# A change to a kernel

A Trainium2 kernel in Tile for eight cores. Each change is traced through the code before it is run; then its result is given, and at the end why.

## The inputs

From the reference program:

~~~python
kernel_name = 'mk_hybrid_d1_jaxref_r8_0cd0e3'
~~~

The reference program's inputs, by name, type and shape, before any split over the cores:

~~~text
L0_attn_a_x: bfloat16 [4, 512, 128]
L0_attn_a_proj_w: bfloat16 [2, 128, 512]
L0_attn_a_proj_b: bfloat16 [2, 512]
L0_attn_a_reto_w: bfloat16 [2, 128, 128]
L0_attn_a_reto_b: bfloat16 [2, 128]
L0_attn_a_ln1_g: bfloat16 [2, 128]
L0_attn_a_ln1_b: bfloat16 [2, 128]
L0_attn_a_ln2_g: bfloat16 [2, 128]
L0_attn_a_ln2_b: bfloat16 [2, 128]
L0_attn_a_ffn1_w: bfloat16 [2, 128, 512]
L0_attn_a_ffn1_b: bfloat16 [2, 512]
L0_attn_a_ffn2_w: bfloat16 [2, 512, 128]
L0_attn_a_ffn2_b: bfloat16 [2, 128]
L0_attn_a_lnf_g: bfloat16 [128]
L0_attn_a_lnf_b: bfloat16 [128]
L0_attn_b_Wq: bfloat16 [16, 128, 8]
L0_attn_b_Wk: bfloat16 [16, 128, 8]
L0_attn_b_Wv: bfloat16 [16, 128, 8]
L0_attn_b_Wo: bfloat16 [128, 128]
L0_attn_b_bo: bfloat16 [128]
L0_ffn_gate_w: bfloat16 [128, 8]
L0_ffn_w1: bfloat16 [8, 128, 512]
L0_ffn_w3: bfloat16 [8, 128, 512]
L0_ffn_w2: bfloat16 [8, 512, 128]
~~~

## The kernel

This version passes the check below.

~~~python
import numpy as np
import ml_dtypes
from concourse import mybir
import concourse.bass as bass
AF = mybir.ActivationFunctionType
ALU = mybir.AluOpType
AX = mybir.AxisListType
F32 = mybir.dt.float32
BF = mybir.dt.bfloat16
HF = mybir.dt.float16
NEG = -1e30
EPS = 1e-5
def input_shard_spec():
    return {"L0_attn_a_x": (("core_a", "core_b"), None, None)}
def _tables():
    gamma = np.float32(1.0) - np.float32(2.0) ** (-5.0 - np.arange(16, dtype=np.float32))
    g = np.repeat(gamma.astype(np.float64), 8)
    hd = np.arange(128)
    r = np.arange(128)
    var = ((hd[:, None] % 32) // 8 == np.arange(4)[None, :]).astype(np.float64)
    block = (hd[:, None] // 8 == hd[None, :] // 8).astype(np.float64)
    ident = np.eye(128)
    tri = (r[None, :] >= r[:, None]).astype(np.float64)
    onesexp = np.broadcast_to((np.arange(32)[None, :] // 8 == np.arange(4)[:, None]).astype(np.float64).reshape(1, 128), (128, 128))
    wvmask = np.broadcast_to(var.T.reshape(1, 512), (128, 512))
    cb = np.concatenate([ident, tri, block, onesexp, wvmask], axis=1)
    pb, pf = [], []
    for half in (0, 1):
        oA, pA, oB, pB = half, 1 - half, 3 - half, 2 + half
        fA, fB = float(half == 1), float(half == 0)
        pos = lambda c: c * 128 + r
        tq = np.stack([g[:, None] ** pos(c)[None, :] for c in (oA, oB)], 1).reshape(128, 256)
        tk = np.stack([g[:, None] ** -pos(c)[None, :].astype(float) for c in (oA, oB)], 1).reshape(128, 1, 256)
        tk = (tk * var[:, :, None]).reshape(128, 1024)
        tkn = np.stack([s * g[None, :] ** -pos(c)[:, None].astype(float) for c, s in ((oA, 1), (pA, 1), (oB, 1), (pB, fB))], 1).reshape(128, 512)
        sc = np.stack([np.full(128, fA), np.full(128, fB)], 1)
        aug = np.zeros((128, 5))
        aug[9::32, 0] = -60000.0
        aug[10::32, 1] = -60000.0
        aug[8::32, 2:5] = 1.0
        aug[9::32, 3] = 60000.0 * (half == 0)
        aug[10::32, 4] = 60000.0 * (half == 1)
        pf.append(np.concatenate([tq, tk, tkn, aug, sc], axis=1))
        causal_n = np.where(r[None, :] <= r[:, None], 0.0, NEG)
        causal_t = causal_n.T
        pb.append(np.concatenate([causal_n, causal_t, block * fA], axis=1))
    return (cb.astype(ml_dtypes.bfloat16), np.stack(pb).astype(ml_dtypes.bfloat16), np.stack(pf).astype(np.float32))
def kernel(tc, ins, outs):
    nc = tc.nc
    V, S, T, G, SP = nc.vector, nc.scalar, nc.tensor, nc.gpsimd, nc.sync
    out = outs[0]
    I = {k.replace("L0_attn_a_", "a_").replace("L0_attn_b_", "b_").replace("L0_ffn_", "f_"): v for k, v in ins.items()}
    cb_np, pb_np, pf_np = _tables()
    cb_d, pb_d, pf_d = nc.inline_tensor(cb_np, "cb"), nc.inline_tensor(pb_np, "pb"), nc.inline_tensor(pf_np, "pf")
    pid = nc.partition_id()
    half = pid % 2
    peer = (pid // 2) * 2 + (1 - half)
    groups = [list(range(8))]
    with (
        tc.sbuf_pool(name="const", bufs=1) as cp,
        tc.sbuf_pool(name="work", bufs=2) as wp,
        tc.psum_pool(name="pbig", bufs=3) as pbig,
        tc.psum_pool(name="psm", bufs=2) as psm,
    ):
        def big():
            return pbig.tile([128, 1024], F32, name="big", tag="big")
        def small():
            return psm.tile([128, 512], F32, name="sm", tag="sm")
        def smallb():
            return psm.tile([128, 512], BF, name="smb", tag="sm")
        def smallh():
            return psm.tile([128, 512], HF, name="smh", tag="sm")
        def load(shape, dt, src, name, eng=SP):
            t = cp.tile(shape, dt, name=name)
            eng.dma_start(out=t[:], in_=src)
            return t
        x0 = cp.tile([128, 4, 128], BF, name="x0")
        xd = I["a_x"][0]
        for s, off in enumerate((half, 1 - half, 3 - half, half + 2)):
            SP.dma_start(out=x0[:, s, :], in_=xd[bass.ds(off * 128, 128), :])
        cb = load(list(cb_np.shape), BF, cb_d[:, :], "cbt", S)
        vec = cp.tile([16, 128], BF, name="vec")
        for k, nm in enumerate(("a_ln1_g", "a_ln1_b", "a_ln2_g", "a_ln2_b")):
            S.dma_start(out=vec[2 * k:2 * k + 2, :], in_=I[nm][:, :])
        S.dma_start(out=vec[8:16, :], in_=I["a_proj_b"][:, :].rearrange("l (c d) -> (l c) d", c=4))
        pw = load([128, 2, 512], BF, I["a_proj_w"][:, :, :].rearrange("l d f -> d l f"), "pw")
        pf = load([128, pf_np.shape[2]], F32, pf_d[bass.ds(half, 1), :, :].rearrange("o p f -> p (o f)"), "pft")
        pb = load([128, pb_np.shape[2]], BF, pb_d[bass.ds(half, 1), :, :].rearrange("o p f -> p (o f)"), "pbt")
        brow = {}
        for nm, w in (("a_proj_b", 512), ("a_reto_b", 128), ("a_ffn1_b", 512), ("a_ffn2_b", 128)):
            t = cp.tile([1, 2, w], BF, name=nm + "row")
            SP.dma_start(out=t[:], in_=I[nm][:, :].unsqueeze(0))
            brow[nm] = t
        rw = load([128, 2, 128], BF, I["a_reto_w"][:, :, :].rearrange("l d f -> d l f"), "rw")
        f1 = load([128, 2, 512], BF, I["a_ffn1_w"][:, :, :].rearrange("l d f -> d l f"), "f1")
        f2 = load([128, 2, 4, 128], BF, I["a_ffn2_w"][:, :, :].rearrange("l (p c) d -> p l c d", c=4), "f2")
        lnf = cp.tile([128, 2, 128], BF, name="lnf")
        SP.dma_start(out=lnf[:, 0, :], in_=I["a_lnf_g"][:].unsqueeze(0).broadcast_to([128, 128]))
        SP.dma_start(out=lnf[:, 1, :], in_=I["a_lnf_b"][:].unsqueeze(0).broadcast_to([128, 128]))
        gwb = load([128, 8], BF, I["f_gate_w"][:, :], "gwb")
        w1 = load([128, 8, 512], BF, I["f_w1"][:, :, :].rearrange("e d f -> d e f"), "w1")
        w3 = load([128, 8, 512], BF, I["f_w3"][:, :, :].rearrange("e d f -> d e f"), "w3")
        w2 = load([128, 8, 4, 128], BF, I["f_w2"][:, :, :].rearrange("e (p c) d -> p e c d", c=4), "w2")
        wqkv = cp.tile([128, 3, 16, 8], BF, name="wqkv")
        for k, nm in enumerate(("b_Wq", "b_Wk", "b_Wv")):
            SP.dma_start(out=wqkv[:, k, :, :], in_=I[nm][:, :, :].rearrange("h d k -> d h k"))
        wo = load([128, 128], BF, I["b_Wo"][:, :], "wo")
        bo = load([1, 128], BF, I["b_bo"][:].unsqueeze(0), "bo")
        identb, tri, block = cb[:, 0:128], cb[:, 128:256], cb[:, 256:384]
        idh = cp.tile([128, 128], HF, name="idh")
        V.tensor_copy(idh[:], identb)
        ident = idh[:]
        onesexp = cb[:, 384:512].rearrange("p (i c) -> p i c", i=4)
        wvmask = cb[:, 512:1024].rearrange("p (i c) -> p i c", i=4)
        tq = pf[:, 0:256]
        tk = pf[:, 256:1280].rearrange("p (i n) -> p i n", i=4)
        tkn = pf[:, 1280:1792].rearrange("p (s c) -> p s c", s=4)
        aug = lambda c: pf[:, 1792 + c:1793 + c]
        fA, fB = pf[:, 1797:1798], pf[:, 1798:1799]
        mN, mT = pb[:, 0:128], pb[:, 128:256]
        blockA = pb[:, 256:384]
        ones = cp.tile([1, 512], BF, name="ones")
        V.memset(ones[:], 1.0)
        vt = smallb()
        T.transpose(vt[:, 0:16], vec[:], identb[0:16, 0:16])
        vT = cp.tile([128, 16], F32, name="vT")
        V.tensor_copy(vT[:], vt[:, 0:16])
        hb = cp.tile([128, 2], F32, name="hb")
        V.tensor_scalar(hb[:], vT[:, 8:16].rearrange("p (l c) -> p l c", l=2)[:, :, 3], 0.5, None, ALU.mult)
        wvx = cp.tile([128, 3, 4, 128], BF, name="wvx")
        bvx = cp.tile([1, 2, 4, 128], BF, name="bvx")
        for l in range(2):
            V.tensor_tensor(wvx[:, l], pw[:, l, 256:384].unsqueeze(1).broadcast_to([128, 4, 128]), wvmask, ALU.mult)
            V.tensor_tensor(bvx[:, l], brow["a_proj_b"][:, l, 256:384].unsqueeze(1).broadcast_to([1, 4, 128]), wvmask[0:1], ALU.mult)
        mhalf = cp.tile([128, 4], F32, name="mhalf")
        V.memset(mhalf[:], -0.5)
        def rsqrt(o, v, n):
            ve = wp.tile([128, n], F32, name="ve%d" % n, tag="ve")
            V.tensor_scalar(ve[:], v, EPS, None, ALU.add)
            G.tensor_tensor(o, ve[:], mhalf[:, 0:n], ALU.pow)
        def ln_stats(x, n, tag):
            st = wp.tile([128, n, 6], F32, name="st" + tag, tag="st")
            mv = wp.tile([128, n, 2], F32, name="mv" + tag, tag="mv")
            for t in range(n):
                V.bn_stats(st[:, t, :], x[:, t, :])
            for t in range(n):
                V.bn_aggr(mv[:, t, :], st[:, t, :])
            rs = wp.tile([128, n], F32, name="rs" + tag, tag="rs")
            rsqrt(rs[:], mv[:, :, 1], n)
            return mv, rs
        def normalize(x, mv, rs, n, dt, tag):
            xh = wp.tile([128, n, 128], dt, name="xh" + tag, tag="xh" + str(dt))
            for t in range(n):
                V.tensor_scalar(xh[:, t, :], x[:, t, :], mv[:, t, 0:1], rs[:, t:t + 1], ALU.subtract, ALU.mult)
            return xh
        mv, rs = ln_stats(x0, 4, "0")
        xr = cp.tile([128, 2, 128], F32, name="xr")
        for t in range(2):
            V.tensor_scalar(xr[:, t, :], x0[:, 2 * t, :], mv[:, 2 * t, 0:1], rs[:, 2 * t:2 * t + 1], ALU.subtract, ALU.mult)
        vr = wp.tile([128, 4], F32, name="vr")
        V.tensor_tensor(vr[:], mv[:, :, 1], rs[:], ALU.mult)
        V.tensor_tensor(vr[:], vr[:], rs[:], ALU.mult)
        rsqrt(vr[:], vr[:], 4)
        V.tensor_tensor(vr[:], vr[:], rs[:], ALU.mult)
        xh = normalize(x0, mv, vr, 4, HF, "l0")
        ubuf = cp.tile([128, 2, 128], BF, name="ubuf")
        uall = cp.tile([128, 8, 256], BF, name="uall")
        for l in range(2):
            nt = 4 if l == 0 else 2
            if l == 1:
                mv, rs = ln_stats(xr, 2, "a1")
                xh = normalize(xr, mv, rs, 2, HF, "a1")
            pt = smallh()
            for t in range(nt):
                T.transpose(pt[:, t * 128:(t + 1) * 128], xh[:, t, :], ident)
            xT = wp.tile([128, nt, 128], HF, name="xT%d" % l)
            V.tensor_scalar(xT[:], pt[:, 0:nt * 128].rearrange("p (t n) -> p t n", t=nt), vT[:, l:l + 1], vT[:, 2 + l:3 + l], ALU.mult, ALU.add)
            own = [0, 2] if l == 0 else [0, 1]
            xo_ap = xT[:, 0::2, :] if l == 0 else xT[:]
            pbias = lambda c: vT[:, 8 + 4 * l + c:9 + 4 * l + c]
            qk = big()
            T.matmul(qk[:, 0:256], lhsT=pw[:, l, 0:128], rhs=xo_ap, start=True, stop=True)
            T.matmul(qk[:, 512:768], lhsT=pw[:, l, 128:256], rhs=xo_ap, start=True, stop=True)
            T.matmul(qk[:, 256:512], lhsT=pw[:, l, 384:512], rhs=xo_ap, start=True, stop=True)
            qT = wp.tile([128, 256], BF, name="qT")
            V.scalar_tensor_tensor(qT[:], qk[:, 0:256], pbias(0), tq, ALU.add, ALU.mult)
            kx = wp.tile([128, 4, 256], BF, name="kx")
            V.scalar_tensor_tensor(kx[:], qk[:, 512:768].unsqueeze(1).broadcast_to([128, 4, 256]), pbias(1), tk, ALU.add, ALU.mult)
            xob = wp.tile([128, 256], HF, name="xob")
            S.activation(xob[:], qk[:, 256:512], AF.Identity, bias=pbias(3))
            th = wp.tile([128, 256], HF, name="th")
            S.activation(th[:], qk[:, 256:512], AF.Tanh, bias=hb[:, l:l + 1], scale=0.5)
            gt = wp.tile([128, 256], HF, name="gt")
            V.scalar_tensor_tensor(gt[:], th[:], 1.0, xob[:], ALU.add, ALU.mult)
            kn = wp.tile([128, nt, 128], BF, name="kn%d" % l)
            vn = wp.tile([128, nt, 128], HF, name="vn%d" % l)
            for t in range(nt):
                if l == 0 and t == 2:
                    continue
                pk = small()
                T.matmul(pk[:, 0:256], lhsT=xT[:, t, :], rhs=pw[:, l, 128:384], start=True, stop=False)
                T.matmul(pk[:, 0:256], lhsT=ones[:, 0:128], rhs=brow["a_proj_b"][:, l, 128:384], start=False, stop=True)
                slot = t if l == 0 else 2 * t
                V.tensor_tensor(kn[:, t, :], pk[:, 0:128], tkn[:, slot, :], ALU.mult)
                S.copy(vn[:, t, :], pk[:, 128:256])
            vx = wp.tile([128, 2, 4, 128], HF, name="vx")
            for t in range(2):
                pv = small()
                T.matmul(pv[:], lhsT=xT[:, own[t], :], rhs=wvx[:, l], start=True, stop=False)
                T.matmul(pv[:], lhsT=ones[:, 0:128], rhs=bvx[:, l], start=False, stop=True)
                S.copy(vx[:, t], pv[:].rearrange("p (i c) -> p i c", i=4))
            sA = wp.tile([128, 128], BF, name="sA")
            sB = wp.tile([128, 128], BF, name="sB")
            if l == 0:
                pu = small()
                T.matmul(pu[:, 0:128], lhsT=kn[:, 1, :], rhs=vn[:, 1, :], start=True, stop=True)
                T.matmul(pu[:, 128:256], lhsT=kn[:, 0, :], rhs=vn[:, 0, :], start=True, stop=False)
                T.matmul(pu[:, 128:256], lhsT=kn[:, 1, :], rhs=vn[:, 1, :], start=False, stop=False)
                T.matmul(pu[:, 128:256], lhsT=kn[:, 3, :], rhs=vn[:, 3, :], start=False, stop=True)
                V.tensor_tensor(sA[:], pu[:, 0:128], blockA, ALU.mult)
                V.tensor_tensor(sB[:], pu[:, 128:256], block, ALU.mult)
            else:
                pu = small()
                for t in range(2):
                    T.matmul(pu[:, t * 128:(t + 1) * 128], lhsT=kn[:, t, :], rhs=vn[:, t, :], start=True, stop=True)
                V.tensor_tensor(ubuf[:], pu[:, 0:256].rearrange("p (t c) -> p t c", t=2), block.unsqueeze(1).broadcast_to([128, 2, 128]), ALU.mult)
                with tc.collective(replica_groups=groups, shared_outs=[uall[:]], sems=1, stream="u") as cc:
                    (recv,) = cc.sems
                    n = cc.remote_dma_broadcast_einops(uall[:], ubuf[:].rearrange("p t c -> p (t c)"), remote_sem=recv, repeat="R p f -> S p R f")
                    cc.wait_inc(recv, n, acquire=[uall[:]])
            scT = wp.tile([128, 2, 4, 4, 128], HF, name="scT")
            for t in range(2):
                for jp in range(2):
                    ps = big()
                    for i in range(4):
                        for jj in range(2):
                            j = 2 * jp + jj
                            T.matmul(ps[:, jj * 512 + i * 128: jj * 512 + (i + 1) * 128], lhsT=kx[32 * j:32 * j + 32, i, t * 128:(t + 1) * 128], rhs=qT[32 * j:32 * j + 32, t * 128:(t + 1) * 128], start=True, stop=True)
                    V.tensor_tensor(scT[:, t, 2 * jp:2 * jp + 2].rearrange("p j i n -> p (j i) n"), ps[:].rearrange("p (a n) -> p a n", n=128), tri.unsqueeze(1).broadcast_to([128, 8, 128]), ALU.mult)
            ret = small()
            for t in range(2):
                for i in range(4):
                    for j in range(4):
                        T.matmul(ret[32 * j:32 * j + 32, t * 128:(t + 1) * 128], lhsT=vx[:, t, i, 32 * j:32 * j + 32], rhs=scT[:, t, j, i, :], start=(t == 0 and i == 0), stop=False, skip_group_check=True, tile_position=(0, 32 * j))
            if l == 1:
                rB = wp.tile([128, 256], BF, name="rB")
                V.tensor_copy(rB[:], uall[:, bass.ds(peer, 1), :].rearrange("p o f -> p (o f)"))
                V.tensor_scalar(sA[:], rB[:, 0:128], fA, None, ALU.mult)
                V.tensor_tensor(sB[:], rB[:, 0:128], ubuf[:, 0, :], ALU.add)
                V.scalar_tensor_tensor(sB[:], rB[:, 128:256], fB, sB[:], ALU.mult, ALU.add)
            T.matmul(ret[:, 0:128], lhsT=sA[:], rhs=qT[:, 0:128], start=False, stop=True, skip_group_check=True)
            T.matmul(ret[:, 128:256], lhsT=sB[:], rhs=qT[:, 128:256], start=False, stop=True, skip_group_check=True)
            gd = wp.tile([128, 256], HF, name="gd")
            V.scalar_tensor_tensor(gd[:], ret[:, 0:256], 0.5, gt[:], ALU.mult, ALU.mult)
            po = small()
            for t in range(2):
                T.matmul(po[:, t * 128:(t + 1) * 128], lhsT=gd[:, t * 128:(t + 1) * 128], rhs=rw[:, l, :], start=True, stop=False)
                T.matmul(po[:, t * 128:(t + 1) * 128], lhsT=ones[:, 0:128], rhs=brow["a_reto_b"][:, l, :], start=False, stop=True)
            V.tensor_tensor(xr[:], po[:, 0:256].rearrange("p (t c) -> p t c", t=2), xr[:], ALU.add)
            mv, rs = ln_stats(xr, 2, "f%d" % l)
            xh2 = normalize(xr, mv, rs, 2, HF, "f%d" % l)
            pt = smallh()
            for t in range(2):
                T.transpose(pt[:, t * 128:(t + 1) * 128], xh2[:, t, :], ident)
            xT2 = wp.tile([128, 256], HF, name="xT2")
            V.tensor_scalar(xT2[:], pt[:, 0:256], vT[:, 4 + l:5 + l], vT[:, 6 + l:7 + l], ALU.mult, ALU.add)
            hh = wp.tile([128, 4, 256], HF, name="hh")
            f1v = f1[:, l, :].rearrange("p (q c) -> p c q", c=4)
            b1v = brow["a_ffn1_b"][:, l, :].rearrange("p (q c) -> p c q", c=4)
            ph = big()
            for c in range(4):
                T.matmul(ph[:, c * 256:(c + 1) * 256], lhsT=f1v[:, c, :], rhs=xT2[:], start=True, stop=False)
                T.matmul(ph[:, c * 256:(c + 1) * 256], lhsT=b1v[:, c, :], rhs=ones[:, 0:256], start=False, stop=True)
                if c % 2 == 1:
                    S.activation(hh[:, c - 1:c + 1, :], ph[:, (c - 1) * 256:(c + 1) * 256].rearrange("p (c n) -> p c n", c=2), AF.Gelu)
            pf2 = small()
            for t in range(2):
                for c in range(4):
                    T.matmul(pf2[:, t * 128:(t + 1) * 128], lhsT=hh[:, c, t * 128:(t + 1) * 128], rhs=f2[:, l, c, :], start=(c == 0), stop=False)
                T.matmul(pf2[:, t * 128:(t + 1) * 128], lhsT=ones[:, 0:128], rhs=brow["a_ffn2_b"][:, l, :], start=False, stop=True)
            V.tensor_tensor(xr[:], pf2[:, 0:256].rearrange("p (t c) -> p t c", t=2), xr[:], ALU.add)
        mv, rs = ln_stats(xr, 2, "lf")
        xhf = normalize(xr, mv, rs, 2, F32, "lf")
        x1 = cp.tile([128, 2, 128], F32, name="x1")
        V.tensor_tensor(xhf[:], xhf[:], lnf[:, 0:1, :].broadcast_to([128, 2, 128]), ALU.mult)
        V.tensor_tensor(xhf[:], xhf[:], lnf[:, 1:2, :].broadcast_to([128, 2, 128]), ALU.add)
        V.tensor_tensor(x1[:], xhf[:], x0[:, 0::2, :], ALU.add)
        def moe(x, odt, nm):
            mv, rs = ln_stats(x, 2, nm)
            xh = normalize(x, mv, rs, 2, HF, nm)
            pt = smallh()
            for t in range(2):
                T.transpose(pt[:, t * 128:(t + 1) * 128], xh[:, t, :], ident)
            xT = wp.tile([128, 256], HF, name="xTm")
            V.tensor_copy(xT[:], pt[:, 0:256])
            pl = small()
            for t in range(2):
                T.matmul(pl[:, t * 8:(t + 1) * 8], lhsT=xT[:, t * 128:(t + 1) * 128], rhs=gwb[:], start=True, stop=True)
            lg = wp.tile([128, 2, 8], F32, name="lg")
            V.tensor_copy(lg[:], pl[:, 0:16].rearrange("p (t e) -> p t e", t=2))
            mx = wp.tile([128, 2, 8], F32, name="mx")
            for t in range(2):
                V.max(out=mx[:, t, :], in_=lg[:, t, :])
            sm = wp.tile([128, 2], F32, name="smid")
            V.tensor_tensor(sm[:], mx[:, :, 0], mx[:, :, 1], ALU.add)
            df = wp.tile([128, 2, 8], F32, name="df")
            for t in range(2):
                V.tensor_scalar(df[:, t, :], lg[:, t, :], 2.0, sm[:, t:t + 1], ALU.mult, ALU.subtract)
            tg = wp.tile([128, 2, 8], F32, name="tg")
            S.activation(tg[:], df[:], AF.Tanh, scale=0.5)
            ge = wp.tile([128, 2, 8], F32, name="ge")
            for t in range(2):
                V.tensor_scalar(ge[:, t, :], lg[:, t, :], mx[:, t, 1:2], None, ALU.is_ge)
            gate = wp.tile([128, 2, 8], HF, name="gate")
            V.scalar_tensor_tensor(gate[:].rearrange("p t e -> p (t e)"), tg[:].rearrange("p t e -> p (t e)"), 1.0, ge[:].rearrange("p t e -> p (t e)"), ALU.add, ALU.mult)
            xg = wp.tile([128, 8, 256], HF, name="xg")
            acc = small()
            def gates(q):
                pg = big()
                for e4 in range(4):
                    e = 4 * q + e4
                    for t in range(2):
                        T.matmul(pg[:, e4 * 256 + t * 128: e4 * 256 + (t + 1) * 128], lhsT=gate[:, t, e:e + 1].broadcast_to([128, 128]), rhs=ident, start=True, stop=True)
                V.tensor_tensor(xg[:, 4 * q:4 * q + 4, :], pg[:].rearrange("p (e n) -> p e n", e=4), xT[:].unsqueeze(1).broadcast_to([128, 4, 256]), ALU.mult)
            def up(e, w, rhs):
                p = big()
                wv = w[:, e, :].rearrange("p (q c) -> p c q", c=4)
                for c in range(4):
                    T.matmul(p[:, c * 256:(c + 1) * 256], lhsT=wv[:, c, :], rhs=rhs, start=True, stop=True)
                return p
            sil = wp.tile([128, 8, 1024], HF, name="sil", bufs=1)
            hs = wp.tile([128, 8, 4, 256], HF, name="hs", bufs=1)
            def silu(e):
                a = up(e, w1, xT[:])
                S.activation(sil[:, e, :], a[:], AF.Silu)
            def down(e):
                for t in range(2):
                    for c in range(4):
                        T.matmul(acc[:, t * 128:(t + 1) * 128], lhsT=hs[:, e, c, t * 128:(t + 1) * 128], rhs=w2[:, e, c, :], start=(e == 0 and t == 0 and c == 0), stop=(e == 7 and c == 3), skip_group_check=True)
            silu(0)
            silu(1)
            gates(0)
            gates(1)
            for e in range(8):
                b = up(e, w3, xg[:, e, :])
                V.tensor_tensor(hs[:, e].rearrange("p c n -> p (c n)"), b[:], sil[:, e, :], ALU.mult)
                if e + 2 < 8:
                    silu(e + 2)
                if e > 0:
                    down(e - 1)
            down(7)
            xo = cp.tile([128, 2, 128], odt, name="xo" + nm)
            V.scalar_tensor_tensor(xo[:].rearrange("p t c -> p (t c)"), acc[:, 0:256], 0.5, x[:].rearrange("p t c -> p (t c)"), ALU.mult, ALU.add)
            return xo
        x2 = moe(x1, F32, "m0")
        V.tensor_tensor(wvx[:, 2], wqkv[:, 2].rearrange("p h k -> p (h k)").unsqueeze(1).broadcast_to([128, 4, 128]), wvmask, ALU.mult)
        wx = cp.tile([128, 2, 4, 128], BF, name="wx")
        G.memset(wx[:], 0.0)
        for k in range(2):
            for i in range(4):
                G.tensor_copy(wx[:, k, i].rearrange("p (j c) -> p j c", j=4)[:, :, 0:8], wqkv[:, k].rearrange("p (j i) d -> p i j d", i=4)[:, i])
        pwo = smallb()
        T.transpose(pwo[:, 0:128], wo[:], identb)
        woT = cp.tile([128, 128], BF, name="woT")
        V.tensor_copy(woT[:], pwo[:, 0:128])
        mv, rs = ln_stats(x2, 2, "at")
        xh = normalize(x2, mv, rs, 2, HF, "at")
        pt = smallh()
        for t in range(2):
            T.transpose(pt[:, t * 128:(t + 1) * 128], xh[:, t, :], ident)
        xTo = cp.tile([128, 2, 128], HF, name="xTo")
        V.tensor_copy(xTo[:], pt[:, 0:256].rearrange("p (t n) -> p t n", t=2))
        xall = cp.tile([128, 8, 256], HF, name="xall")
        with tc.collective(replica_groups=groups, shared_outs=[xall[:]], sems=1, stream="x") as cc:
            (recv,) = cc.sems
            n = cc.remote_dma_broadcast_einops(xall[:], xTo[:].rearrange("p t n -> p (t n)"), remote_sem=recv, repeat="R p f -> S p R f")
            cc.wait_inc(recv, n, acquire=[xall[:]])
        xTp = cp.tile([128, 2, 128], HF, name="xTp")
        qx = cp.tile([128, 4, 2, 128], HF, name="qx")
        qx2 = cp.tile([128, 4, 2, 128], HF, name="qx2")
        kx = cp.tile([128, 4, 4, 128], HF, name="kxb")
        vx = cp.tile([128, 4, 4, 128], HF, name="vxb")
        nmx = cp.tile([128, 2, 4, 128], HF, name="nmx")
        V.memset(nmx[:], 0.0)
        def proj(w, src):
            p = big()
            for i in range(4):
                T.matmul(p[:, i * 256:(i + 1) * 256], lhsT=wx[:, w, i], rhs=src[:], start=True, stop=True)
            return p[:].rearrange("p (i t n) -> p i t n", i=4, t=2)
        def vproj(src, o):
            for t in range(2):
                pv = small()
                T.matmul(pv[:], lhsT=src[:, t, :], rhs=wvx[:, 2], start=True, stop=True)
                V.tensor_copy(vx[:, 2 * t + o], pv[:].rearrange("p (i c) -> p i c", i=4))
        p = proj(0, xTo)
        for t in range(2):
            V.tensor_scalar(qx[:, :, t, :], p[:, :, t, :], aug(t), None, ALU.add)
        p = proj(1, xTo)
        S.activation(kx[:, :, 0::2, :], p, AF.Identity, bias=aug(2))
        vproj(xTo, 0)
        V.tensor_copy(xTp[:].rearrange("p t n -> p (t n)"), xall[:, bass.ds(peer, 1), :].rearrange("p o f -> p (o f)"))
        p = proj(1, xTp)
        for t in range(2):
            S.activation(kx[:, :, 2 * t + 1, :], p[:, :, t, :], AF.Identity, bias=aug(3 + t))
        vproj(xTp, 1)
        nd = small()
        first = [True] * 4
        grp = [(0, (0, 1)), (0, (2, 3))] + [(1, (i,)) for i in range(4)]
        def pass1(g):
            t, il = grp[g]
            nb = 2 + 2 * t
            W = nb * 128
            for jp in range(2):
                ps = big()
                for ii, i in enumerate(il):
                    for jj in range(2):
                        j = 2 * jp + jj
                        o = jj * 512 + ii * W
                        T.matmul(ps[:, o:o + W], lhsT=qx[32 * j:32 * j + 32, i, t, :], rhs=kx[32 * j:32 * j + 32, i, 0:nb, :], start=(ii == 0), stop=False, skip_group_check=True)
                for jj in range(2):
                    for ii in range(len(il)):
                        o = jj * 512 + (ii + 1) * W
                        T.matmul(ps[:, o - 256:o - 128], lhsT=identb, rhs=mN, start=False, stop=True, skip_group_check=True)
                V.tensor_reduce(nmx[:, t, il[0]:il[-1] + 1, 64 * jp + 8:64 * jp + 64:32].rearrange("p i j -> p j i"), ps[:].rearrange("p (j i n) -> p j i n", j=2, n=W), AX.X, ALU.max, negate=True)
        def pass2(g):
            t, il = grp[g]
            nb = 2 + 2 * t
            W = nb * 128
            pq = small()
            for ii, i in enumerate(il):
                T.matmul(pq[:, ii * 128:(ii + 1) * 128], lhsT=wx[:, 0, i], rhs=xTo[:, t, :], start=True, stop=False)
                T.matmul(pq[:, ii * 128:(ii + 1) * 128], lhsT=nmx[:, t, i, :], rhs=ident, start=False, stop=True)
            S.activation(qx2[:, il[0]:il[-1] + 1, t, :], pq[:, 0:128 * len(il)].rearrange("p (i n) -> p i n", n=128), AF.Identity, bias=aug(t))
            pT = wp.tile([128, 4, len(il), W], HF, name="pT%d" % t, tag="pT", bufs=3)
            for jp in range(2):
                ps = big()
                for ii, i in enumerate(il):
                    for b in range(nb):
                        for jj in range(2):
                            j = 2 * jp + jj
                            o = jj * 512 + ii * W + b * 128
                            T.matmul(ps[:, o:o + 128], lhsT=kx[32 * j:32 * j + 32, i, b, :], rhs=qx2[32 * j:32 * j + 32, i, t, :], start=(ii == 0 and b == 0), stop=False, skip_group_check=True)
                for jj in range(2):
                    for ii in range(len(il)):
                        o = jj * 512 + (ii + 1) * W
                        T.matmul(ps[:, o - 256:o - 128], lhsT=identb, rhs=mT, start=False, stop=True, skip_group_check=True)
                S.activation(pT[:, 2 * jp:2 * jp + 2], ps[:].rearrange("p (j i n) -> p j i n", j=2, n=W), AF.Exp, scale=float(1.0 / np.sqrt(8.0)))
            return pT
        def av(g, pT):
            t, il = grp[g]
            nb = 2 + 2 * t
            for ii, i in enumerate(il):
                for b in range(nb):
                    for j in range(4):
                        T.matmul(nd[32 * j:32 * j + 32, t * 128:(t + 1) * 128], lhsT=vx[:, b, i, 32 * j:32 * j + 32], rhs=pT[:, j, ii, b * 128:(b + 1) * 128], start=first[j], stop=False, skip_group_check=True, tile_position=(0, 32 * j))
                        first[j] = False
                    for j in range(4):
                        T.matmul(nd[32 * j:32 * j + 32, 256 + t * 128:256 + (t + 1) * 128], lhsT=onesexp[:, i, :], rhs=pT[:, j, ii, b * 128:(b + 1) * 128], start=False, stop=(t == 1 and i == 3 and b == nb - 1), skip_group_check=True, tile_position=(0, 32 * j))
        pTs = {}
        for g in range(8):
            if g < 6:
                pass1(g)
            if 1 <= g <= 6:
                pTs[g - 1] = pass2(g - 1)
            if g >= 2:
                av(g - 2, pTs[g - 2])
        rc = wp.tile([128, 256], F32, name="rc")
        V.reciprocal(rc[:], nd[:, 256:512])
        ao = wp.tile([128, 256], HF, name="ao")
        V.tensor_tensor(ao[:], nd[:, 0:256], rc[:], ALU.mult)
        po = small()
        for t in range(2):
            T.matmul(po[:, t * 128:(t + 1) * 128], lhsT=ao[:, t * 128:(t + 1) * 128], rhs=woT[:], start=True, stop=False)
            T.matmul(po[:, t * 128:(t + 1) * 128], lhsT=ones[:, 0:128], rhs=bo[:], start=False, stop=True)
        x3 = cp.tile([128, 2, 128], F32, name="x3")
        V.tensor_tensor(x3[:], po[:, 0:256].rearrange("p (t c) -> p t c", t=2), x2[:], ALU.add)
        x4 = moe(x3, BF, "m1")
        oall = cp.tile([128, 8, 256], BF, name="oall")
        with tc.collective(replica_groups=groups, shared_outs=[oall[:]], sems=1, stream="o") as cc:
            (recv,) = cc.sems
            n = cc.remote_dma_broadcast_einops(oall[:], x4[:].rearrange("p t n -> p (t n)"), remote_sem=recv, repeat="R p f -> S p R f")
            cc.wait_inc(recv, n, acquire=[oall[:]])
        ov = oall[:].rearrange("p (b h) (t d) -> p b h t d", h=2, t=2)
        od = out[:, :, :].rearrange("b (c p) d -> p b c d", p=128)
        for h in range(2):
            SP.dma_start(out=od[:, :, h, :], in_=ov[:, :, h, 0, :])
            S.dma_start(out=od[:, :, 3 - h, :], in_=ov[:, :, h, 1, :])
~~~

## The check

Each version is built for the chip and then run in the instruction-level simulator with its race detector on. The run must end, and the outputs must be finite and agree with the reference within bounds. A version can fail by a data race, a semaphore race, a deadlock, NaN or inf, wrong values, a read of memory that it has not written, or a refusal by the build. The simulator fills memory that was never written with NaN and refuses most reads of bytes that still belong to an earlier tile. Tile gives a tile its slot at its first write; tiles of one tag take their slots in the order in which the code first writes them, while other ready work may be reordered; a deadlock over slots is found when the kernel is built.

## Change 1, to the kernel above

~~~diff
--- before.py
+++ after.py
@@ -392,82 +392,123 @@
                 pv = small()
                 T.matmul(pv[:], lhsT=src[:, t, :], rhs=wvx[:, 2], start=True, stop=True)
                 V.tensor_copy(vx[:, 2 * t + o], pv[:].rearrange("p (i c) -> p i c", i=4))
-        p = proj(0, xTo)
-        for t in range(2):
-            V.tensor_scalar(qx[:, :, t, :], p[:, :, t, :], aug(t), None, ALU.add)
-        p = proj(1, xTo)
-        S.activation(kx[:, :, 0::2, :], p, AF.Identity, bias=aug(2))
-        vproj(xTo, 0)
-        V.tensor_copy(xTp[:].rearrange("p t n -> p (t n)"), xall[:, bass.ds(peer, 1), :].rearrange("p o f -> p (o f)"))
-        p = proj(1, xTp)
-        for t in range(2):
-            S.activation(kx[:, :, 2 * t + 1, :], p[:, :, t, :], AF.Identity, bias=aug(3 + t))
-        vproj(xTp, 1)
-        nd = small()
+        nd = None
         first = [True] * 4
         grp = [(0, (0, 1)), (0, (2, 3))] + [(1, (i,)) for i in range(4)]
-        def pass1(g):
+        rc = wp.tile([128, 256], F32, name="rc")
+        ao = wp.tile([128, 256], HF, name="ao")
+        pTs = {}
+        def p1mm(g, jp):
             t, il = grp[g]
             nb = 2 + 2 * t
             W = nb * 128
-            for jp in range(2):
-                ps = big()
-                for ii, i in enumerate(il):
-                    for jj in range(2):
-                        j = 2 * jp + jj
-                        o = jj * 512 + ii * W
-                        T.matmul(ps[:, o:o + W], lhsT=qx[32 * j:32 * j + 32, i, t, :], rhs=kx[32 * j:32 * j + 32, i, 0:nb, :], start=(ii == 0), stop=False, skip_group_check=True)
+            ps = big()
+            ops = []
+            for ii, i in enumerate(il):
+                for jj in range(2):
+                    j = 2 * jp + jj
+                    o = jj * 512 + ii * W
+                    ops.append(lambda o=o, j=j, i=i, ii=ii: T.matmul(ps[:, o:o + W], lhsT=qx[32 * j:32 * j + 32, i, t, :], rhs=kx[32 * j:32 * j + 32, i, 0:nb, :], start=(ii == 0), stop=False, skip_group_check=True))
+            def fin():
                 for jj in range(2):
                     for ii in range(len(il)):
                         o = jj * 512 + (ii + 1) * W
                         T.matmul(ps[:, o - 256:o - 128], lhsT=identb, rhs=mN, start=False, stop=True, skip_group_check=True)
                 V.tensor_reduce(nmx[:, t, il[0]:il[-1] + 1, 64 * jp + 8:64 * jp + 64:32].rearrange("p i j -> p j i"), ps[:].rearrange("p (j i n) -> p j i n", j=2, n=W), AX.X, ALU.max, negate=True)
-        def pass2(g):
+            return ops, fin
+        def q2(g):
             t, il = grp[g]
-            nb = 2 + 2 * t
-            W = nb * 128
             pq = small()
             for ii, i in enumerate(il):
                 T.matmul(pq[:, ii * 128:(ii + 1) * 128], lhsT=wx[:, 0, i], rhs=xTo[:, t, :], start=True, stop=False)
                 T.matmul(pq[:, ii * 128:(ii + 1) * 128], lhsT=nmx[:, t, i, :], rhs=ident, start=False, stop=True)
             S.activation(qx2[:, il[0]:il[-1] + 1, t, :], pq[:, 0:128 * len(il)].rearrange("p (i n) -> p i n", n=128), AF.Identity, bias=aug(t))
-            pT = wp.tile([128, 4, len(il), W], HF, name="pT%d" % t, tag="pT", bufs=3)
-            for jp in range(2):
-                ps = big()
-                for ii, i in enumerate(il):
-                    for b in range(nb):
-                        for jj in range(2):
-                            j = 2 * jp + jj
-                            o = jj * 512 + ii * W + b * 128
-                            T.matmul(ps[:, o:o + 128], lhsT=kx[32 * j:32 * j + 32, i, b, :], rhs=qx2[32 * j:32 * j + 32, i, t, :], start=(ii == 0 and b == 0), stop=False, skip_group_check=True)
+        def p2mm(g, jp):
+            t, il = grp[g]
+            nb = 2 + 2 * t
+            W = nb * 128
+            if jp == 0:
+                pTs[g] = wp.tile([128, 4, len(il), W], HF, name="pT%d" % t, tag="pT", bufs=3)
+            pT = pTs[g]
+            ps = big()
+            ops = []
+            for ii, i in enumerate(il):
+                for b in range(nb):
+                    for jj in range(2):
+                        j = 2 * jp + jj
+                        o = jj * 512 + ii * W + b * 128
+                        ops.append(lambda o=o, j=j, i=i, b=b, ii=ii: T.matmul(ps[:, o:o + 128], lhsT=kx[32 * j:32 * j + 32, i, b, :], rhs=qx2[32 * j:32 * j + 32, i, t, :], start=(ii == 0 and b == 0), stop=False, skip_group_check=True))
+            def fin():
                 for jj in range(2):
                     for ii in range(len(il)):
                         o = jj * 512 + (ii + 1) * W
                         T.matmul(ps[:, o - 256:o - 128], lhsT=identb, rhs=mT, start=False, stop=True, skip_group_check=True)
                 S.activation(pT[:, 2 * jp:2 * jp + 2], ps[:].rearrange("p (j i n) -> p j i n", j=2, n=W), AF.Exp, scale=float(1.0 / np.sqrt(8.0)))
-            return pT
-        def av(g, pT):
+            return ops, fin
+        def both(a, b):
+            (o1, f1_), (o2, f2_) = a, b
+            n = max(len(o1), len(o2)) // 2
+            for k in range(n):
+                for o in (o1, o2):
+                    for f in o[2 * k:2 * k + 2]:
+                        f()
+            f2_()
+            f1_()
+        def one(a):
+            for f in a[0]:
+                f()
+            a[1]()
+        def av(g):
             t, il = grp[g]
+            pT = pTs[g]
             nb = 2 + 2 * t
-            for ii, i in enumerate(il):
-                for b in range(nb):
+            order = [b for b in range(nb) if b != nb - 2] + [nb - 2]
+            for b in order:
+                for ii, i in enumerate(il):
                     for j in range(4):
                         T.matmul(nd[32 * j:32 * j + 32, t * 128:(t + 1) * 128], lhsT=vx[:, b, i, 32 * j:32 * j + 32], rhs=pT[:, j, ii, b * 128:(b + 1) * 128], start=first[j], stop=False, skip_group_check=True, tile_position=(0, 32 * j))
                         first[j] = False
                     for j in range(4):
-                        T.matmul(nd[32 * j:32 * j + 32, 256 + t * 128:256 + (t + 1) * 128], lhsT=onesexp[:, i, :], rhs=pT[:, j, ii, b * 128:(b + 1) * 128], start=False, stop=(t == 1 and i == 3 and b == nb - 1), skip_group_check=True, tile_position=(0, 32 * j))
-        pTs = {}
-        for g in range(8):
-            if g < 6:
-                pass1(g)
-            if 1 <= g <= 6:
-                pTs[g - 1] = pass2(g - 1)
-            if g >= 2:
-                av(g - 2, pTs[g - 2])
-        rc = wp.tile([128, 256], F32, name="rc")
-        V.reciprocal(rc[:], nd[:, 256:512])
-        ao = wp.tile([128, 256], HF, name="ao")
-        V.tensor_tensor(ao[:], nd[:, 0:256], rc[:], ALU.mult)
+                        T.matmul(nd[32 * j:32 * j + 32, 256 + t * 128:256 + (t + 1) * 128], lhsT=onesexp[:, i, :], rhs=pT[:, j, ii, b * 128:(b + 1) * 128], start=False, stop=(t == 1 and i == 3 and b == order[-1]), skip_group_check=True, tile_position=(0, 32 * j))
+        def norm(t):
+            c = slice(t * 128, (t + 1) * 128)
+            V.reciprocal(rc[:, c], nd[:, 256 + t * 128:384 + t * 128])
+            V.tensor_tensor(ao[:, c], nd[:, c], rc[:, c], ALU.mult)
+        ET = mybir.EngineType
+        with tc.manual_schedule(engines={ET.PE, ET.DVE, ET.Activation}):
+            p = proj(0, xTo)
+            for t in range(2):
+                V.tensor_scalar(qx[:, :, t, :], p[:, :, t, :], aug(t), None, ALU.add)
+            p = proj(1, xTo)
+            S.activation(kx[:, :, 0::2, :], p, AF.Identity, bias=aug(2))
+            vproj(xTo, 0)
+            V.tensor_copy(xTp[:].rearrange("p t n -> p (t n)"), xall[:, bass.ds(peer, 1), :].rearrange("p o f -> p (o f)"))
+            p = proj(1, xTp)
+            S.activation(kx[:, :, 1, :], p[:, :, 0, :], AF.Identity, bias=aug(3))
+            one(p1mm(0, 0))
+            one(p1mm(0, 1))
+            S.activation(kx[:, :, 3, :], p[:, :, 1, :], AF.Identity, bias=aug(4))
+            one(p1mm(1, 0))
+            vproj(xTp, 1)
+            q2(0)
+            nd = small()
+            for g in range(6):
+                if g < 5:
+                    both(p2mm(g, 0), p1mm(g + 1, 1))
+                else:
+                    one(p2mm(g, 0))
+                if g < 4:
+                    both(p2mm(g, 1), p1mm(g + 2, 0))
+                else:
+                    one(p2mm(g, 1))
+                if g > 0:
+                    av(g - 1)
+                if g < 5:
+                    q2(g + 1)
+                if g == 3:
+                    norm(0)
+            av(5)
+            norm(1)
         po = small()
         for t in range(2):
             T.matmul(po[:, t * 128:(t + 1) * 128], lhsT=ao[:, t * 128:(t + 1) * 128], rhs=woT[:], start=True, stop=False)
~~~

### Trace

1. The diff, in order.
 - The straight-line `proj`/`vproj` calls are deleted and come back at the end, inside `tc.manual_schedule(engines={ET.PE, ET.DVE, ET.Activation})`.
 - `nd = small()` becomes `nd = None`, assigned after `q2(0)` (tag `sm`, 2 slots of one bank).
 - `rc`, `ao` (SBUF, `wp`) are named earlier.
 - `pass1` becomes `p1mm(g, jp)`, returning deferred matmuls and a `fin`.
 - `pass2` splits into `q2(g)` and `p2mm(g, jp)`.
 - `both` interleaves two lists, and `one` runs one.
 - `av` reads `pTs[g]`, swaps its loops and puts block `nb - 2` last.
 - `norm(t)` normalizes one half of `nd`, with `norm(0)` at `g == 3`.
 - The driver loop is rewritten.

2. Closures. Do the deferred lambdas see stale loop variables? `lambda o=o, j=j, i=i, ii=ii` freezes the loop variables, and `p2mm` freezes `b` too. `ps`, `t`, `nb`, `W` and `pT` are locals of one call and are not reassigned. `nd` is a late-bound local of `kernel`; the first `av` runs at g=1, after `nd = small()`. Names resolve.

3. Coverage of `both`. For g=0, `p2mm(0,0)` has 2·2·2 = 8 matmuls and `p1mm(1,1)` has 2·2 = 4; n = 4, slices 0:2, 2:4, 4:6, 6:8 exhaust both lists. For g=2, lengths are 8 (1·4·2) and 2; again n = 4. Nothing is dropped. `f2_()` then `f1_()` add the masks after all score matmuls.

4. `kx` blocks before reads. Slots 0 and 2 come from `kx[:, :, 0::2, :]`, slot 1 from the `aug(3)` activation, slot 3 from `aug(4)`. `p1mm(0,0)` and `p1mm(0,1)` have t=0, nb=2 and read `kx[..., 0:2, :]`: slots 0 and 1, both written earlier in the code. Slot 3 is first read at t=1, in `p1mm(2,0)` during g=0, after its activation. `vx` slots 1 and 3 come from `vproj(xTp, 1)`, before any `av`. `xTp` is copied from `xall` after the collective's `acquire`, as its own tile before `proj(1, xTp)`.

5. `nmx` before `q2`. `q2(0)` follows `p1mm(0,0)` and `p1mm(0,1)`. `q2(1)` needs `p1mm(1,0)` (prologue) and `p1mm(1,1)` (g=0). `q2(2)` needs `p1mm(2,0)` (g=0 second pair) and `p1mm(2,1)` (g=1 first pair). `q2(5)` at g=4 needs `p1mm(5,0)` (g=3) and `p1mm(5,1)` (g=4). All twelve halves occur: jp=1 for 1..5 at g=0..4, jp=0 for 2..5 at g=0..3, plus three in the prologue. `p2mm(g, ·)` reads `qx2`, written by the preceding `q2(g)`. The other `nmx` columns hold the memset's zeros.

6. Slots of `big` under in-order engines. Could PE wait for a slot whose last reader lies behind that same write? Prologue: proj 0, proj 1 and proj xTp take three slots. `p1mm(0,0)` needs proj 0's slot, freed by earlier DVE adds; `p1mm(0,1)` needs another, freed by the earlier ACT write of `kx` 0 and 2. The xTp projection lives until `aug(4)`, but only one score tile is live beside it in code order. In the loop a `both` holds two tiles, and their `fin` readers stand before the next pair. At most two of three must be live, so no cycle forms.

7. Slots of `sm`. First writes: four `pv`, pq0, pq1 (end of g=0), `nd` (`av(0)` at g=1), pq2, and so on. `nd = small()` stands before pq1 but takes nothing until `av(0)`. By then pq0's reader, the ACT `qx2` write, is earlier, so a slot frees. Afterwards `nd` holds one and pq2..pq5 rotate through the other, each read right after. `po` comes later. No deadlock.

8. `pT`, 3 buffers. 4·2·256 = 4·1·512 elements, the same size. `p2mm(g,0)` writes pT g while pT g−1 awaits `av(g-1)` in that iteration. Two are live; three suffice.

9. Row tiles and banks. `both` mixes row groups: at g=0 `p2mm(0,0)` uses j = 0,1 and `p1mm(1,1)` uses j = 2,3. Could two row tiles meet in one bank? That is the collision the Trainium skill's PSUM page warns of. Output offset is `jj * 512`, so each j has its own bank of 512 fp32, and the two `ps` tiles are distinct. Four row tiles, four banks. Within a bank the list keeps one j. The mask matmul has K=128 and occupies all row groups, so it is not a row tile disjoint from them. The mixing closes on disjoint banks.

10. Written bits in `ps`. For t=0, ii=0 uses start=True at columns 0:256; ii=1 uses start=False at 256:512, where bits are cleared, so it overwrites. For `p2mm` only (ii=0, b=0) starts. The mask hits o−256:o−128: block 0 of 2, or block 2 of 4, the own block as before. PE issue order within a bank is kept.

11. `nd` accumulation and order. `first[j]` starts each 32-partition quadrant once, at group 0, b=1. The bank bits there clear, and later columns overwrite then add. At t=0 order is [1, 0], at t=1 [0, 1, 3, 2]; every block appears once. For numerator and denominator the sums only reorder. The stop uses `order[-1]`, the last one.

12. `norm(0)` in the middle. At g=3 groups 0 and 1, the t=0 ones, finished at g=1 and g=2; columns 0:128 and 256:384 are final. `av(2)` wrote 128:256 and 384:512 of the same bank, and `av(3)` follows. Could DVE's read collide with PE? Tile serializes same-bank accesses of two engines within a tensor, so the read waits on `av(2)` and `av(3)` waits on the read. Does reading before a stop matter? The PSUM page says `last_mm` has no effect and a synchronised mid-group read is allowed; those matmuls carry `skip_group_check`. DVE's second operand `rc` is SBUF, so only one PSUM input. Values are final and written.

13. `ao` and `rc` halves are disjoint, written by `norm(0)` and `norm(1)`, and `po` reads both later. DVE writes HF to SBUF: legal. `manual_schedule` itself is not printed; code order has been shown to be executable for its three engines.

14. Weighing. No certain fault appears. The riskiest access is `norm(0)` reading `nd` between `av(2)` and `av(3)`; same-bank serialization within one tile and the earlier completion of t=0 groups close it. The forecast is that it passes, with residue in the unseen scheduling context.

Verdict before the run: it passes the check (chance of passing: 84 in 100).

### Result

The version passed the check.

## Why change 1 passed

A near version produced NaN or inf:

~~~text
concourse.bass_interp.WorkerFailure: Worker process crashed during simulation: 1 (exit code 1), 2 (exit code 1), 3 (exit code 1), 4 (exit code 1), 5 (exit code 1), 6 (exit code 1), 7 (exit code 1), 8 (exit code 1)
Worker 1 raised bass_rust.NonfiniteError: pT0_952 has 574 nonfinite elements, 0.8758544921875%
(The other workers' errors are in this exception's `raised`, and on stderr.)
~~~

From that version to this one:

~~~diff
--- before.py
+++ after.py
@@ -438,9 +438,11 @@
                         j = 2 * jp + jj
                         o = jj * 512 + ii * W + b * 128
-                        ops.append(lambda o=o, j=j, i=i, b=b, ii=ii: T.matmul(ps[:, o:o + 128], lhsT=kx[32 * j:32 * j + 32, i, b, :], rhs=qx2[32 * j:32 * j + 32, i, t, :], start=(ii == 0 and b == 0), stop=(ii == len(il) - 1 and b == nb - 1), skip_group_check=True))
+                        ops.append(lambda o=o, j=j, i=i, b=b, ii=ii: T.matmul(ps[:, o:o + 128], lhsT=kx[32 * j:32 * j + 32, i, b, :], rhs=qx2[32 * j:32 * j + 32, i, t, :], start=(ii == 0 and b == 0), stop=False, skip_group_check=True))
             def fin():
+                for jj in range(2):
+                    for ii in range(len(il)):
+                        o = jj * 512 + (ii + 1) * W
+                        T.matmul(ps[:, o - 256:o - 128], lhsT=identb, rhs=mT, start=False, stop=True, skip_group_check=True)
                 S.activation(pT[:, 2 * jp:2 * jp + 2], ps[:].rearrange("p (j i n) -> p j i n", j=2, n=W), AF.Exp, scale=float(1.0 / np.sqrt(8.0)))
-                d = pT[:, 2 * jp:2 * jp + 2, :, W - 256:W - 128]
-                G.affine_select(out=d, in_=d, pattern=[[0, 2], [0, len(il)], [1, 128]], compare_op=ALU.is_ge, fill=0.0, base=0, channel_multiplier=-1)
             return ops, fin
         def both(a, b):
~~~

The place most easily broken is the causal mask in pass 2. `nmx` holds the negated maximum over masked scores, since `p1mm` adds `mN` before its `tensor_reduce`. A score for a future key is not bounded by that maximum. In `p2mm`, `fin` adds `mT`, about -1e30 at those positions, to `ps` columns `o - 256:o - 128` before the `AF.Exp`. The exponent is therefore hugely negative there and the fp16 `pT` gets 0; allowed entries stay near 1 or below.

The near version dropped that matmul and ran `Exp` on raw scores, with `G.affine_select` zeroing future keys afterwards. A scaled excess above about 11.1 passes fp16's largest value, 65504, so the write becomes inf. The message names `pT0_952`: 574 nonfinite at 0.8758544921875% means 65536 elements. That is 128 partitions times 2·2·128, exactly the slice `d` at t=0, so the check likely tripped on `affine_select`'s operand. Its fill would likely have replaced those values (not run past the error).

The deciding rule, mask before the exponential, comes from the code; that nonfinite values stop the run comes from the message.

The trace in hindsight. The forecast came right, but the trace only touched the place that decides it: step 3 has `fin` adding the masks "after all score matmuls", and step 10 puts them on "block 0 of 2, or block 2 of 4", which recounts correctly. Neither asks whether unmasked scores could overflow the fp16 `pT` in `Exp`, which is what the near version shows. Step 13 rests on the unprinted `manual_schedule`, as it says. The pass settles at the build the slot counts of steps 6 to 8, and in the simulator the mid-kernel `norm(0)` of step 12; it settles nothing about the chip.

To carry over. When a softmax mask moves from before the exponential to after it, check whether the subtracted maximum still bounds the entries to be masked, and whether the exponential's output dtype can hold them.
